# A change to a kernel

A Trainium2 kernel in Tile for eight cores. Each change is traced through the code before it is run; then its result is given, and at the end why.

## The inputs

From the reference program:

~~~python
kernel_name = 'mk_prb_d1_jaxref_r4_a6d52a'
~~~

The reference program's inputs, by name, type and shape, before any split over the cores:

~~~text
L0_attn_x: bfloat16 [1, 4096, 256]
L0_attn_Wq: bfloat16 [256, 256]
L0_attn_bq: bfloat16 [256]
L0_attn_Wk: bfloat16 [256, 256]
L0_attn_bk: bfloat16 [256]
L0_attn_Wv: bfloat16 [256, 256]
L0_attn_bv: bfloat16 [256]
L0_attn_Wo: bfloat16 [256, 256]
L0_attn_bo: bfloat16 [256]
L0_attn_gamma: bfloat16 [256]
L0_attn_beta: bfloat16 [256]
L0_attn_W1: bfloat16 [256, 1024]
L0_attn_b1: bfloat16 [1024]
L0_attn_W2: bfloat16 [1024, 256]
L0_attn_b2: bfloat16 [256]
L0_ffn_gate_w: bfloat16 [8, 256]
L0_ffn_gate_b: bfloat16 [8]
L0_ffn_up_w: bfloat16 [8, 816, 256]
L0_ffn_up_b: bfloat16 [8, 816]
L0_ffn_gp_w: bfloat16 [8, 816, 256]
L0_ffn_gp_b: bfloat16 [8, 816]
L0_ffn_down_w: bfloat16 [8, 256, 816]
L0_ffn_down_b: bfloat16 [8, 256]
~~~

## The kernel

This version passes the check below. Lines that stand in the diff are not repeated here, as marked.

~~~python
import concourse.bass as bass
from concourse import mybir
from concourse.dve_ops import TENSOR_MUL_SAT
FP = mybir.dt.float32
BF = mybir.dt.bfloat16
I32 = mybir.dt.int32
I16 = mybir.dt.int16
U32 = mybir.dt.uint32
ACT = mybir.ActivationFunctionType
ALU = mybir.AluOpType
AX = mybir.AxisListType
ENG = mybir.EngineType
NEG = -1e30
BIG = 3.0e38
def input_shard_spec():
    return {}
def kernel(tc, ins, outs):
    nc = tc.nc
    x = ins["L0_attn_x"][0]
    out = outs[0][0]
    D, T, E, F, FF = 256, 512, 8, 816, 1024
    scale = 32.0 ** -0.5
    why = "the core index is in range(8)"
# ... lines 24 to 34 stand in the diff
        lstart = nc.s_assert_within(pid_s * T - (pid_s > 0) * 64, 0, 4032, skip_runtime_bounds_check_because=why)
        rstart = nc.s_assert_within(pid_s * T + T - (pid_s > 6) * 64, 0, 4032, skip_runtime_bounds_check_because=why)
        nc.sync.dma_start(out=own[:], in_=x[bass.ds(pid_s * T, T), :].rearrange("(t p) d -> p t d", p=128))
# ... lines 38 to 168 stand in the diff
            for c0, c1 in ((0, 512), (512, 640)):
# ... lines 170 to 199 stand in the diff
        top = cp.tile([128, 4, 8], FP, name="top")
# ... lines 201 to 221 stand in the diff
        L = cp.tile([128, 2, 4, E], FP, name="L")
        i8 = iota8[:].broadcast_to([128, 4, E])
        for r in range(2):
            ir = idf[:, :, r:r + 1].broadcast_to([128, 4, E])
            nc.vector.tensor_tensor(out=M[:, r], in0=i8, in1=ir, op=ALU.is_equal)
            nc.vector.tensor_tensor(out=L[:, r], in0=i8, in1=ir, op=ALU.is_gt)
# ... lines 228 to 240 stand in the diff
        cnt = cp.tile([128, 2, E], I32, name="cnt")
        nc.vector.tensor_scalar(cnt[:, 0, :], p2[:, 0:E], 1.0, None, ALU.max)
        nc.vector.tensor_copy(cnt[:, 1, :], p2[:, E:2 * E])
        pos = cp.tile([128, 4, E], FP, name="pos")
        posl = cp.tile([128, 4, E], FP, name="posl")
        nc.vector.tensor_copy(pos[:], pos_ps)
        nc.vector.tensor_tensor(out=posl[:], in0=pos[:], in1=sel[:, 0], op=ALU.mult)
# ... lines 248 to 263 stand in the diff
                if et == ENG.PE:
                    eng.move_shape([eng.shape_register(8 + e)], [[(0, n)]])
                if et == ENG.Activation:
                    eng.move_shape([eng.shape_register(8 + e)], [[(1, n), (512, 7)]])
        def pe(ap, e):
            return ap.shape_from_register(nc.tensor.shape_register(e))
        def ac(ap, e):
            return ap.shape_from_register(nc.scalar.shape_register(e))
# ... lines 272 to 405 stand in the diff
            for c in range(4):
# ... lines 407 to 429 stand in the diff
~~~

## The check

Each version is built for the chip and then run in the instruction-level simulator with its race detector on. The run must end, and the outputs must be finite and agree with the reference within bounds. A version can fail by a data race, a semaphore race, a deadlock, NaN or inf, wrong values, a read of memory that it has not written, or a refusal by the build. The simulator fills memory that was never written with NaN and refuses most reads of bytes that still belong to an earlier tile. Tile gives a tile its slot at its first write; tiles of one tag take their slots in the order in which the code first writes them, while other ready work may be reordered; a deadlock over slots is found when the kernel is built. The race detector takes semaphore waits and drains, with what follows from them, as order. Queue order serves between TensorE's matmuls and transposes, except in the row-tile case below; on another engine it does not order a compute instruction's write after an earlier compute instruction's read, whatever the distance. It also counts as data races, when nothing orders them, two engines on one PSUM bank and 32-partition quadrant, reads included; two matmuls from different row tiles of one tiling mode into one bank and quadrant; and two Pool instructions in which different Q7 cores both read or both write the same 16 partitions, the cores being counted from each operand's start partition. A wait on an engine's compute instruction covers its earlier compute instructions. Most reads of SBUF or PSUM bytes last written under another tensor's name are refused, padding included.

## Change 1, to the kernel above

~~~diff
--- before.py
+++ after.py
@@ -24,11 +24,18 @@
     with tc.sbuf_pool(name="const", bufs=1) as cp, \
          tc.sbuf_pool(name="work", bufs=2) as wp, \
          tc.psum_pool(name="psS", bufs=2) as psS, \
+         tc.psum_pool(name="psA", bufs=2) as psA, \
          tc.psum_pool(name="psM", bufs=4) as psM:
-        def ps():
-            return psM.tile([128, 512], FP, name="mm", tag="mm")
-        def psb():
-            return psM.tile([128, 1024], BF, name="mmb", tag="mm")
+        def ps(pool=psM):
+            return pool.tile([128, 512], FP, name="mm", tag="mm")
+        def psb(pool=psM):
+            return pool.tile([128, 1024], BF, name="mmb", tag="mm")
+        ident = cp.tile([128, 128], BF, name="ident")
+        nc.gpsimd.memset(ident[:], 0.0)
+        nc.gpsimd.affine_select(out=ident[:], in_=ident[:], compare_op=ALU.not_equal, fill=1.0,
+                                base=0, pattern=[[-1, 128]], channel_multiplier=1)
+        mhalf = cp.tile([128, 8], FP, name="mhalf")
+        nc.gpsimd.memset(mhalf[:], -0.5)
         pid_s = nc.sync.partition_id()
         own = cp.tile([128, 4, D], BF, name="x_own")
         halo = cp.tile([128, D], BF, name="x_halo")
@@ -38,131 +45,130 @@
         nc.sync.dma_start(out=halo[0:64, :], in_=x[bass.ds(lstart, 64), :])
         nc.sync.dma_start(out=halo[64:128, :], in_=x[bass.ds(rstart, 64), :])
         W = {}
-        for n in ("Wk", "Wq", "Wv", "Wo"):
+        def load_w(n):
             W[n] = cp.tile([128, 2, D], BF, name=n)
             nc.sync.dma_start(out=W[n][:], in_=ins["L0_attn_" + n][:, :].rearrange("(k p) n -> p k n", p=128))
-        wq, wk, wv, wo = W["Wq"], W["Wk"], W["Wv"], W["Wo"]
+        for n in ("Wk", "Wq", "Wv"):
+            load_w(n)
         w1 = cp.tile([128, 2, FF], BF, name="w1")
         w2 = cp.tile([128, 8, D], BF, name="w2")
-        RQ, RK, RV, RG, RB, R1, RD, RGW, RGP = 0, 2, 4, 6, 8, 10, 18, 34, 50
-        brow = cp.tile([128, 128], BF, name="brow")
-        nc.gpsimd.memset(brow[:], 0.0)
-        def row(eng, at, n, src):
-            eng.dma_start(out=brow[at:at + n, :], in_=src)
         two = "(a b) -> a b"
-        row(nc.scalar, RQ, 2, ins["L0_attn_bq"][:].rearrange(two, b=128))
-        row(nc.scalar, RK, 2, ins["L0_attn_bk"][:].rearrange(two, b=128))
-        row(nc.scalar, RGW, 16, ins["L0_ffn_gate_w"][:, :].rearrange("e (k b) -> (e k) b", b=128))
-        row(nc.scalar, RV, 2, ins["L0_attn_bv"][:].rearrange(two, b=128))
-        row(nc.gpsimd, RG, 2, ins["L0_attn_gamma"][:].rearrange(two, b=128))
-        row(nc.gpsimd, RB, 2, ins["L0_attn_beta"][:].rearrange(two, b=128))
-        row(nc.gpsimd, R1, 8, ins["L0_attn_b1"][:].rearrange(two, b=128))
-        row(nc.gpsimd, RD, 16, ins["L0_ffn_down_b"][:, :].rearrange("e (k b) -> (e k) b", b=128))
-        gpb, upb = ins["L0_ffn_gp_b"], ins["L0_ffn_up_b"]
-        row(nc.gpsimd, RGP, 48, gpb[:, 0:768].rearrange("e (m b) -> e m b", b=128))
-        row(nc.gpsimd, RGP + 48, 8, gpb[:, 688:816])
-        ubr = cp.tile([128, F], BF, name="ubr")
-        nc.gpsimd.memset(ubr[:], 0.0)
-        nc.gpsimd.dma_start(out=ubr[0:E, :], in_=upb[:, :])
-        bc = cp.tile([128, 4, D], BF, name="bc")
-        for i, n in enumerate(("gamma", "beta", "b2", "bo")):
-            nc.gpsimd.dma_start(out=bc[:, i, :], in_=ins["L0_attn_" + n][None, :].broadcast_to([128, D]))
+        RQ, RK, RV, RGW, NA = 0, 2, 4, 6, 22
+        rowa = cp.tile([NA, 128], BF, name="rowa")
+        for at, n, src in ((RGW, 16, ins["L0_ffn_gate_w"][:, :].rearrange("e (k b) -> (e k) b", b=128)),
+                           (RK, 2, ins["L0_attn_bk"][:].rearrange(two, b=128)),
+                           (RQ, 2, ins["L0_attn_bq"][:].rearrange(two, b=128)),
+                           (RV, 2, ins["L0_attn_bv"][:].rearrange(two, b=128))):
+            nc.scalar.dma_start(out=rowa[at:at + n, :], in_=src)
         gbb = cp.tile([128, 1, E], BF, name="gbb")
         nc.scalar.dma_start(out=gbb[:, 0, :], in_=ins["L0_ffn_gate_b"][None, :].broadcast_to([128, E]))
         gT, uT, dT = [], [], []
+        dL = cp.tile([128, E, D], BF, name="dL")
         for e in range(E):
             g = cp.tile([128, 2, F], BF, name=f"gT{e}")
             u = cp.tile([128, 2, F], BF, name=f"uT{e}")
-            d = cp.tile([128, 7, D], BF, name=f"dT{e}")
+            d = cp.tile([128, 6, D], BF, name=f"dT{e}")
             nc.sync.dma_start_transpose(out=g[:], in_=ins["L0_ffn_gp_w"][e])
             nc.sync.dma_start_transpose(out=u[:], in_=ins["L0_ffn_up_w"][e])
-            nc.sync.dma_start_transpose(out=d[:, 0:6, :], in_=ins["L0_ffn_down_w"][e][:, 0:768])
-            nc.sync.dma_start_transpose(out=d[:, 6:7, :], in_=ins["L0_ffn_down_w"][e][:, 688:816])
-            nc.gpsimd.memset(d[0:80, 6, :], 0.0)
+            if e == 0:
+                load_w("Wo")
+                nc.sync.dma_start_transpose(out=dL[:].rearrange("p e d -> p (e d)").rearrange("p (o n) -> p o n", o=1),
+                                            in_=ins["L0_ffn_down_w"][:, :, 688:816].rearrange("e d f -> (e d) f"))
+            nc.sync.dma_start_transpose(out=d[:], in_=ins["L0_ffn_down_w"][e][:, 0:768])
             gT.append(g); uT.append(u); dT.append(d)
-            if e == 0:
+            if e == 1:
                 nc.sync.dma_start(out=w1[:], in_=ins["L0_attn_W1"][:, :].rearrange("(k p) n -> p k n", p=128))
                 nc.sync.dma_start(out=w2[:], in_=ins["L0_attn_W2"][:, :].rearrange("(k p) n -> p k n", p=128))
-        ident = cp.tile([128, 128], BF, name="ident")
-        nc.gpsimd.memset(ident[:], 0.0)
-        nc.gpsimd.affine_select(out=ident[:], in_=ident[:], compare_op=ALU.not_equal, fill=1.0,
-                                base=0, pattern=[[-1, 128]], channel_multiplier=1)
+        wq, wk, wv, wo = W["Wq"], W["Wk"], W["Wv"], W["Wo"]
+        def down_w(e, m, k):
+            return dT[e][:, m, k * 128:(k + 1) * 128] if m < 6 else dL[:, e, k * 128:(k + 1) * 128]
         ones = cp.tile([128, 128], BF, name="ones")
-        nc.gpsimd.memset(ones[:], 1.0)
+        nc.vector.memset(ones[:], 1.0)
         zero = cp.tile([128, 128], BF, name="zero")
-        nc.gpsimd.memset(zero[:], 0.0)
-        mhalf = cp.tile([128, 8], FP, name="mhalf")
-        nc.gpsimd.memset(mhalf[:], -0.5)
+        nc.vector.memset(zero[:], 0.0)
         tri = cp.tile([128, 128], BF, name="tri")
-        nc.gpsimd.memset(tri[:], 1.0)
-        nc.gpsimd.affine_select(out=tri[:], in_=tri[:], compare_op=ALU.is_ge, fill=0.0,
-                                base=0, pattern=[[1, 128]], channel_multiplier=-1)
+        nc.vector.memset(tri[:], 1.0)
         masks = cp.tile([128, 3, 256], BF, name="masks")
-        nc.gpsimd.memset(masks[:], 0.0)
+        nc.vector.memset(masks[:], 0.0)
+        tab = cp.tile([128, 9, 64], BF, name="tab")
+        nc.vector.memset(tab[:], 0.0)
+        nc.vector.memset(tab[:, 0, :], NEG)
+        nc.vector.memset(tab[:, 8, :], NEG)
+        last = cp.tile([128, 1], FP, name="last")
+        nc.vector.memset(last[:], 1.0)
+        nc.vector.memset(last[0:80, :], 0.0)
+        pid_v = nc.gpsimd.partition_id()
         for i in range(3):
             nc.gpsimd.affine_select(out=masks[:, i, :], in_=masks[:, i, :], compare_op=ALU.is_ge, fill=NEG,
                                     base=0, pattern=[[1, 256]], channel_multiplier=-1)
             nc.gpsimd.affine_select(out=masks[:, i, :], in_=masks[:, i, :], compare_op=ALU.is_ge, fill=NEG,
                                     base=128, pattern=[[-1, 256]], channel_multiplier=1)
-        tab = cp.tile([128, 9, 64], BF, name="tab")
-        nc.gpsimd.memset(tab[:], 0.0)
-        nc.gpsimd.memset(tab[:, 0, :], NEG)
-        nc.gpsimd.memset(tab[:, 8, :], NEG)
-        pid_v = nc.gpsimd.partition_id()
-        nc.gpsimd.tensor_tensor(out=masks[:, 0, 0:64], in0=masks[:, 0, 0:64],
-                                in1=tab[:, bass.ds(pid_v, 1), :], op=ALU.add)
-        nc.gpsimd.tensor_tensor(out=masks[:, 2, 192:256], in0=masks[:, 2, 192:256],
-                                in1=tab[:, bass.ds(pid_v + 1, 1), :], op=ALU.add)
-        iota = cp.tile([128, 1024], I16, name="iota")
-        nc.gpsimd.iota(iota[:], pattern=[[1, 1024]], base=0, channel_multiplier=0)
-        iota8 = cp.tile([128, 1, E], FP, name="iota8")
-        nc.gpsimd.iota(iota8[:], pattern=[[0, 1], [1, E]], base=0, channel_multiplier=0, allow_small_or_imprecise_dtypes=True)
-        iotap = cp.tile([128, 1], FP, name="iotap")
-        nc.gpsimd.iota(iotap[:], pattern=[[0, 1]], base=0, channel_multiplier=1, allow_small_or_imprecise_dtypes=True)
-        yT = []
-        for e in range(3):
-            yT.append(cp.tile([128, 2, 512], BF, name=f"yT{e}"))
-            nc.gpsimd.memset(yT[e][:], 0.0)
-        yT = [yT[e % 3] for e in range(E)]
+            if i == 0:
+                nc.gpsimd.tensor_tensor(out=masks[:, 0, 0:64], in0=masks[:, 0, 0:64],
+                                        in1=tab[:, bass.ds(pid_v, 1), :], op=ALU.add)
         def ln_stats(src, n, nm):
             st = wp.tile([128, n, 6], FP, name="st" + nm)
             mv = wp.tile([128, n, 2], FP, name="mv" + nm)
             for i in range(n):
                 nc.vector.bn_stats(out=st[:, i, :], in_=src(i))
+            for i in range(n):
                 nc.vector.bn_aggr(out=mv[:, i, :], in_=st[:, i, :])
             rs = wp.tile([128, n], FP, name="rs" + nm)
             nc.gpsimd.tensor_scalar(rs[:], mv[:, :, 1], 1e-5, None, ALU.add)
             nc.gpsimd.tensor_tensor(out=rs[:], in0=rs[:], in1=mhalf[:, 0:n], op=ALU.pow)
             return mv, rs
-        mv, rs = ln_stats(lambda i: own[:, i, :] if i < 4 else halo[:], 5, "1")
+        with tc.high_priority():
+            mv, rs = ln_stats(lambda i: own[:, i, :] if i < 4 else halo[:], 5, "1")
         xn = cp.tile([128, 5, D], BF, name="xn")
         for i in (4, 0, 1, 2, 3):
             src = own[:, i, :] if i < 4 else halo[:]
             nc.vector.tensor_scalar(xn[:, i, :], src, mv[:, i, 0:1], rs[:, i:i + 1], ALU.subtract, ALU.mult)
+        nc.gpsimd.tensor_tensor(out=masks[:, 2, 192:256], in0=masks[:, 2, 192:256],
+                                in1=tab[:, bass.ds(pid_v + 1, 1), :], op=ALU.add)
+        nc.gpsimd.affine_select(out=tri[:], in_=tri[:], compare_op=ALU.is_ge, fill=0.0,
+                                base=0, pattern=[[1, 128]], channel_multiplier=-1)
+        iota8 = cp.tile([128, 1, E], FP, name="iota8")
+        nc.gpsimd.iota(iota8[:], pattern=[[0, 1], [1, E]], base=0, channel_multiplier=0, allow_small_or_imprecise_dtypes=True)
+        iotap = cp.tile([128, 1], FP, name="iotap")
+        nc.gpsimd.iota(iotap[:], pattern=[[0, 1]], base=0, channel_multiplier=1, allow_small_or_imprecise_dtypes=True)
+        iota = cp.tile([128, 1024], I16, name="iota")
+        nc.gpsimd.iota(iota[:], pattern=[[1, 1024]], base=0, channel_multiplier=0)
         xT = cp.tile([128, 2, 512], BF, name="xT")
         for k in range(2):
-            p = psb()
+            p = psb(psA)
             for t in range(4):
                 nc.tensor.transpose(p[:, t * 128:(t + 1) * 128], own[:, t, k * 128:(k + 1) * 128], ident[:])
             nc.scalar.copy(xT[:, k, :], p[:, 0:512])
+        cola = cp.tile([128, NA], FP, name="cola")
+        colab = cp.tile([128, NA], BF, name="colab")
+        p = psb(psA)
+        nc.tensor.transpose(p[:, 0:NA], rowa[:], ident[0:NA, 0:NA])
+        nc.vector.tensor_copy(cola[:], p[:, 0:NA])
+        nc.vector.tensor_copy(colab[:], p[:, 0:NA])
+        qb = cp.tile([128, 2], FP, name="qb")
+        nc.vector.tensor_scalar(qb[:], cola[:, RQ:RQ + 2], scale, None, ALU.mult)
+        gwT = colab[:, RGW:RGW + 16].rearrange("p (e k) -> p k e", k=2)
+        pgate = ps(psA)
+        for t in range(4):
+            for k in range(2):
+                nc.tensor.matmul(pgate[:, t * E:(t + 1) * E], xT[:, k, t * 128:(t + 1) * 128], gwT[:, k, :],
+                                 start=k == 0, stop=k == 1)
+        for k in range(2):
+            nc.tensor.matmul(pgate[:, 32:40], ones[:], gwT[:, k, :], start=k == 0, stop=k == 1)
         xnT = cp.tile([128, 2, 640], BF, name="xnT")
         for k in range(2):
             p = psb()
+            for t in range(4):
+                nc.tensor.transpose(p[:, t * 128:(t + 1) * 128], xn[:, t, k * 128:(k + 1) * 128], ident[:])
             nc.tensor.transpose(p[:, 512:640], xn[:, 4, k * 128:(k + 1) * 128], ident[:])
-            for t in range(4):
-                nc.tensor.transpose(p[:, t * 128:(t + 1) * 128], xn[:, t, k * 128:(k + 1) * 128], ident[:])
-            nc.vector.tensor_copy(xnT[:, k, 64:576], p[:, 0:512])
-            nc.vector.tensor_copy(xnT[:, k, 0:64], p[:, 512:576])
-            nc.vector.tensor_copy(xnT[:, k, 576:640], p[:, 576:640])
-        bcol = cp.tile([128, 128], FP, name="bcol")
-        bcolb = cp.tile([128, 128], BF, name="bcolb")
-        p = psb()
-        nc.tensor.transpose(p[:, 0:128], brow[:], ident[:])
-        nc.vector.tensor_copy(bcol[:], p[:, 0:128])
-        nc.vector.tensor_copy(bcolb[:], p[:, 0:128])
-        def col(r):
-            return bcol[:, r:r + 1]
-        gwT = bcolb[:, RGW:RGW + 16].rearrange("p (e k) -> p k e", k=2)
+            if k == 0:
+                nc.vector.tensor_copy(xnT[:, k, 64:576], p[:, 0:512])
+                nc.vector.tensor_copy(xnT[:, k, 0:64], p[:, 512:576])
+                nc.vector.tensor_copy(xnT[:, k, 576:640], p[:, 576:640])
+            else:
+                nc.scalar.copy(xnT[:, k, 64:576], p[:, 0:512])
+                nc.scalar.copy(xnT[:, k, 0:64], p[:, 512:576])
+                nc.scalar.copy(xnT[:, k, 576:640], p[:, 576:640])
         qT = cp.tile([128, 2, 512], BF, name="qT")
         kT = cp.tile([128, 2, 640], BF, name="kT")
         for m in range(2):
@@ -170,30 +176,23 @@
                 p = ps()
                 for k in range(2):
                     nc.tensor.matmul(p[:, 0:c1 - c0], wk[:, k, m * 128:(m + 1) * 128], xnT[:, k, c0:c1], start=k == 0, stop=k == 1)
-                nc.scalar.activation(kT[:, m, c0:c1], p[:, 0:c1 - c0], ACT.Identity, bias=col(RK + m))
+                nc.scalar.activation(kT[:, m, c0:c1], p[:, 0:c1 - c0], ACT.Identity, bias=cola[:, RK + m:RK + m + 1])
             p = ps()
             for k in range(2):
                 nc.tensor.matmul(p[:], wq[:, k, m * 128:(m + 1) * 128], xnT[:, k, 64:576], start=k == 0, stop=k == 1)
-            nc.scalar.activation(qT[:, m, :], p[:], ACT.Identity, bias=col(RQ + m))
+            nc.scalar.activation(qT[:, m, :], p[:], ACT.Identity, bias=qb[:, m:m + 1], scale=scale)
         v = cp.tile([128, 5, 8, 33], BF, name="v")
-        nc.gpsimd.memset(v[:, :, :, 32:33], 1.0)
+        nc.vector.memset(v[:, :, :, 32:33], 1.0)
         for j in range(5):
             p = ps()
             for k in range(2):
                 nc.tensor.matmul(p[:, 0:D], xnT[:, k, j * 128:(j + 1) * 128], wv[:, k, :], start=k == 0, stop=k == 1)
-            nc.vector.tensor_copy(v[:, j, :, 0:32], p[:, 0:D].rearrange("p (h d) -> p h d", h=8))
+            nc.scalar.copy(v[:, j, :, 0:32], p[:, 0:D].rearrange("p (h d) -> p h d", h=8))
         lg = cp.tile([128, 4, E], FP, name="lg")
-        p = ps()
-        for t in range(4):
-            for k in range(2):
-                nc.tensor.matmul(p[:, t * E:(t + 1) * E], xT[:, k, t * 128:(t + 1) * 128], gwT[:, k, :],
-                                 start=k == 0, stop=k == 1)
-        for k in range(2):
-            nc.tensor.matmul(p[:, 32:40], ones[:], gwT[:, k, :], start=k == 0, stop=k == 1)
         G = cp.tile([128, 1, E], FP, name="G")
-        nc.vector.tensor_copy(G[:, 0, :], p[:, 32:40])
+        nc.vector.tensor_copy(G[:, 0, :], pgate[:, 32:40])
         nc.vector.tensor_tensor(out=lg[:], in0=G[:].broadcast_to([128, 4, E]), in1=mv[:, 0:4, 0:1].broadcast_to([128, 4, E]), op=ALU.mult)
-        nc.vector.tensor_tensor(out=lg[:], in0=p[:, 0:32].rearrange("p (t e) -> p t e", t=4), in1=lg[:], op=ALU.subtract)
+        nc.vector.tensor_tensor(out=lg[:], in0=pgate[:, 0:32].rearrange("p (t e) -> p t e", t=4), in1=lg[:], op=ALU.subtract)
         rs3 = rs[:].rearrange("p (t o) -> p t o", o=1)[:, 0:4, :]
         nc.vector.tensor_tensor(out=lg[:], in0=lg[:], in1=rs3.broadcast_to([128, 4, E]), op=ALU.mult)
         nc.vector.tensor_tensor(out=lg[:], in0=lg[:], in1=gbb[:].broadcast_to([128, 4, E]), op=ALU.add)
@@ -201,21 +200,8 @@
         idx = cp.tile([128, 4, 8], U32, name="idx")
         for t in range(4):
             nc.vector.max(out=top[:, t, :], in_=lg[:, t, :])
+        for t in range(4):
             nc.vector.max_index(idx[:, t, :], top[:, t, :], lg[:, t, :])
-        ex = cp.tile([128, 4, E], FP, name="ex")
-        nc.vector.tensor_tensor(out=ex[:], in0=top[:], in1=top[:, :, 0:1].broadcast_to([128, 4, E]), op=ALU.subtract)
-        nc.scalar.activation(ex[:], ex[:], ACT.Exp)
-        Z = cp.tile([128, 4], FP, name="Z")
-        nc.vector.tensor_reduce(out=Z[:], in_=ex[:], axis=AX.X, op=ALU.add)
-        nc.vector.scalar_tensor_tensor(Z[:], Z[:], 1e-20, ex[:, :, 0], ALU.mult, ALU.add)
-        nc.vector.tensor_tensor(out=Z[:], in0=Z[:], in1=ex[:, :, 1], op=ALU.add)
-        nc.vector.reciprocal(Z[:], Z[:])
-        meta = cp.tile([128, 2, 4, 3], BF, name="meta")
-        for r in range(2):
-            for t in range(4):
-                nc.gpsimd.memset(meta[:, r, t, 0:1], 128.0 * t)
-            nc.gpsimd.tensor_copy(meta[:, r, :, 1], iotap[:].broadcast_to([128, 4]))
-            nc.vector.tensor_tensor(out=meta[:, r, :, 2], in0=ex[:, :, r], in1=Z[:], op=ALU.mult)
         idf = cp.tile([128, 4, 2], FP, name="idf")
         nc.vector.tensor_copy(idf[:], idx[:, :, 0:2])
         M = cp.tile([128, 2, 4, E], FP, name="M")
@@ -228,13 +214,13 @@
         sel = cp.tile([128, 2, 4, E], BF, name="sel")
         nc.vector.tensor_tensor(out=sel[:, 0], in0=M[:, 0], in1=M[:, 1], op=ALU.add)
         nc.vector.tensor_tensor(out=sel[:, 1], in0=L[:, 0], in1=L[:, 1], op=ALU.add)
-        p = ps()
+        p = ps(psA)
         pos_ps = p[:, 0:32].rearrange("p (t e) -> p t e", t=4)
         nc.tensor.matmul(p[:, 0:32], tri[:], sel[:, 0].rearrange("p t e -> p (t e)"), start=True, stop=False, skip_group_check=True)
         for s in range(1, 4):
             nc.tensor.matmul(p[:, s * E:32], ones[:], sel[:, 0, 0:4 - s].rearrange("p t e -> p (t e)"),
                              start=False, stop=s == 3, skip_group_check=True)
-        p2 = ps()
+        p2 = ps(psA)
         for r in range(2):
             for t in range(4):
                 nc.tensor.matmul(p2[:, r * E:(r + 1) * E], ones[:], sel[:, r, t, :], start=t == 0, stop=t == 3)
@@ -248,16 +234,40 @@
         nc.vector.tensor_scalar(posl[:], posl[:], -1.0, None, ALU.add)
         offb = p2[:, E:2 * E].rearrange("p (o e) -> p o e", o=1).broadcast_to([128, 4, E])
         nc.vector.tensor_tensor(out=pos[:], in0=offb, in1=pos[:], op=ALU.add)
-        gp = cp.tile([128, 2, 4], FP, name="gp")
-        for r in range(2):
-            nc.vector.tensor_tensor(out=M[:, r], in0=M[:, r], in1=pos[:], op=ALU.mult)
-            nc.vector.tensor_reduce(out=gp[:, r], in_=M[:, r], axis=AX.X, op=ALU.add)
-        nc.vector.tensor_scalar(gp[:], gp[:], -1.0, None, ALU.add)
+        RG, RB, R1, RD, RGP, NB = 0, 2, 4, 12, 28, 84
+        rowb = cp.tile([NB, 128], BF, name="rowb")
+        gpb, upb = ins["L0_ffn_gp_b"], ins["L0_ffn_up_b"]
+        for at, n, src in ((RGP, 48, gpb[:, 0:768].rearrange("e (m b) -> e m b", b=128)),
+                           (RGP + 48, 8, gpb[:, 688:816]),
+                           (RD, 16, ins["L0_ffn_down_b"][:, :].rearrange("e (k b) -> (e k) b", b=128)),
+                           (R1, 8, ins["L0_attn_b1"][:].rearrange(two, b=128)),
+                           (RG, 2, ins["L0_attn_gamma"][:].rearrange(two, b=128)),
+                           (RB, 2, ins["L0_attn_beta"][:].rearrange(two, b=128))):
+            nc.gpsimd.dma_start(out=rowb[at:at + n, :], in_=src)
+        ubr = cp.tile([128, F], BF, name="ubr")
+        nc.vector.memset(ubr[:], 0.0)
+        nc.gpsimd.dma_start(out=ubr[0:E, :], in_=upb[:, :])
+        bc = cp.tile([128, 4, D], BF, name="bc")
+        for i, n in ((3, "bo"), (1, "beta"), (2, "b2"), (0, "gamma")):
+            nc.gpsimd.dma_start(out=bc[:, i, :], in_=ins["L0_attn_" + n][None, :].broadcast_to([128, D]))
+        yT = []
+        for e in range(2):
+            yT.append(cp.tile([128, 2, 512], BF, name=f"yT{e}"))
+            nc.vector.memset(yT[e][:], 0.0)
+        yT = [yT[e % 2] for e in range(E)]
+        colb = cp.tile([128, NB], FP, name="colb")
+        p = psb(psA)
+        nc.tensor.transpose(p[:, 0:NB], rowb[:], ident[0:NB, 0:NB])
+        nc.vector.tensor_copy(colb[:], p[:, 0:NB])
+        nc.vector.memset(colb[0:80, RGP + 48:RGP + 56], 0.0)
+        def col(r):
+            return colb[:, r:r + 1]
         hints = "an expert gets at most one slot per token"
-        offs = [nc.values_load(cnt[0:1, 1, e:e + 1], engines=[ENG.Pool], min_val=0, max_val=1024,
-                               skip_runtime_bounds_check_because=hints) for e in range(E)]
-        for eng, et in ((nc.tensor, ENG.PE), (nc.scalar, ENG.Activation), (nc.vector, ENG.DVE)):
-            for e in range(E):
+        offs = {}
+        def extents(e):
+            offs[e] = nc.values_load(cnt[0:1, 1, e:e + 1], engines=[ENG.Pool], min_val=0, max_val=1024,
+                                     skip_runtime_bounds_check_because=hints)
+            for eng, et in ((nc.tensor, ENG.PE), (nc.scalar, ENG.Activation), (nc.vector, ENG.DVE)):
                 n = nc.values_load(cnt[0:1, 0, e:e + 1], engines=[et], min_val=1, max_val=512,
                                    skip_runtime_bounds_check_because=hints)
                 eng.move_shape([eng.shape_register(e)], [[(1, n)]])
@@ -272,134 +282,200 @@
         def dv(ap, e):
             return ap.shape_from_register(nc.vector.shape_register(e))
         bow = cp.tile([128, D], FP, name="bow")
-        p = ps()
-        for k in range(2):
-            nc.tensor.matmul(p[:, 0:D], bcolb[:, RV + k:RV + k + 1].broadcast_to([128, 128]), wo[:, k, :], start=k == 0, stop=k == 1)
-        nc.vector.tensor_tensor(out=bow[:], in0=p[:, 0:D], in1=bc[:, 3, :], op=ALU.add)
-        nc.gpsimd.tensor_tensor(out=bc[:, 2, :], in0=bc[:, 2, :], in1=bc[:, 1, :], op=ALU.add)
         res = cp.tile([128, 4, D], FP, name="res")
         xres = cp.tile([128, 4, D], FP, name="xres")
-        for t in range(4):
-            nc.gpsimd.tensor_tensor(out=res[:, t, :], in0=xn[:, t, :], in1=bow[:], op=ALU.add)
-            nc.gpsimd.tensor_tensor(out=xres[:, t, :], in0=own[:, t, :], in1=bc[:, 2, :], op=ALU.add)
-        x1pre = cp.tile([128, 4, D], FP, name="x1pre")
+        def residuals():
+            p = ps(psA)
+            for k in range(2):
+                nc.tensor.matmul(p[:, 0:D], colab[:, RV + k:RV + k + 1].broadcast_to([128, 128]), wo[:, k, :], start=k == 0, stop=k == 1)
+            nc.vector.tensor_tensor(out=bow[:], in0=p[:, 0:D], in1=bc[:, 3, :], op=ALU.add)
+            nc.gpsimd.tensor_tensor(out=bc[:, 2, :], in0=bc[:, 2, :], in1=bc[:, 1, :], op=ALU.add)
+            for t in range(4):
+                nc.gpsimd.tensor_tensor(out=res[:, t, :], in0=xn[:, t, :], in1=bow[:], op=ALU.add)
+            for t in range(4):
+                nc.gpsimd.tensor_tensor(out=xres[:, t, :], in0=own[:, t, :], in1=bc[:, 2, :], op=ALU.add)
         z = cp.tile([128, 4, D], BF, name="z")
-        for t in range(4):
+        P, PT, oo = {}, {}, {}
+        def scores(t, bp):
             mi = 0 if t == 0 else (2 if t == 3 else 1)
-            P = wp.tile([128, 8, 256], BF, name="P")
-            mx = wp.tile([128, 2, 4], FP, name="mx")
-            for bp in range(2):
-                S = psS.tile([128, 2, 512], FP, name="S")
+            if bp == 0:
+                P[t] = wp.tile([128, 8, 256], BF, name="P")
+            mx = wp.tile([128, 2, 2], FP, name="mx")
+            S = []
+            for b in range(2):
+                S.append(psS.tile([128, 2, 256], FP, name="S"))
+                nc.tensor.matmul(S[b][:], ident[:], masks[:, mi:mi + 1, :].broadcast_to([128, 2, 256]), start=True, stop=False,
+                                 skip_group_check=True)
+            for o in range(2):
                 for b in range(2):
-                    nc.tensor.matmul(S[:, b, :], ident[:], masks[:, mi:mi + 1, :].broadcast_to([128, 2, 256]), start=True, stop=False,
+                    r = 32 * (2 * bp + b)
+                    nc.tensor.matmul(S[b][:, o, :], qT[r:r + 32, o, t * 128:(t + 1) * 128],
+                                     kT[r:r + 32, o, t * 128:t * 128 + 256], start=False, stop=True,
                                      skip_group_check=True)
+            for b in range(2):
+                nc.vector.tensor_reduce(out=mx[:, b, :], in_=S[b][:], axis=AX.X, op=ALU.max, negate=True)
                 for o in range(2):
-                    for b in range(2):
-                        r = 32 * (2 * bp + b)
-                        nc.tensor.matmul(S[:, b, o * 256:(o + 1) * 256], qT[r:r + 32, o, t * 128:(t + 1) * 128],
-                                         kT[r:r + 32, o, t * 128:t * 128 + 256], start=False, stop=True,
-                                         skip_group_check=True)
-                nc.vector.tensor_reduce(out=mx[:, bp, :], in_=S[:].rearrange("p b (o n) -> p (b o) n", o=2), axis=AX.X, op=ALU.max)
-                nc.vector.tensor_scalar(mx[:, bp, :], mx[:, bp, :], -scale, None, ALU.mult)
-                for b in range(2):
-                    for o in range(2):
-                        nc.scalar.activation(P[:, o * 4 + 2 * bp + b, :], S[:, b, o * 256:(o + 1) * 256], ACT.Exp,
-                                             bias=mx[:, bp, b * 2 + o:b * 2 + o + 1], scale=scale)
-            PT = wp.tile([128, 2, 8, 128], BF, name="PT")
+                    nc.scalar.activation(P[t][:, o * 4 + 2 * bp + b, :], S[b][:, o, :], ACT.Exp, bias=mx[:, b, o:o + 1])
+        def flip(t):
+            PT[t] = wp.tile([128, 2, 8, 128], BF, name="PT")
             for kt in range(2):
-                p = psb()
+                p = psb(psA)
                 for h in range(8):
-                    nc.tensor.transpose(p[:, h * 128:(h + 1) * 128], P[:, h, kt * 128:(kt + 1) * 128], ident[:])
-                nc.vector.tensor_copy(PT[:, kt, :, :], p[:].rearrange("p (h q) -> p h q", h=8))
-            O = ps()
+                    nc.tensor.transpose(p[:, h * 128:(h + 1) * 128], P[t][:, h, kt * 128:(kt + 1) * 128], ident[:])
+                nc.vector.tensor_copy(PT[t][:, kt, :, :], p[:].rearrange("p (h q) -> p h q", h=8))
+        def pv(t):
+            O = ps(psA)
             for h in range(8):
                 for kt in range(2):
-                    nc.tensor.matmul(O[:, h * 33:(h + 1) * 33], PT[:, kt, h, :], v[:, t + kt, h, :],
+                    nc.tensor.matmul(O[:, h * 33:(h + 1) * 33], PT[t][:, kt, h, :], v[:, t + kt, h, :],
                                      start=kt == 0, stop=kt == 1)
             Ov = O[:, 0:264].rearrange("p (h d) -> p h d", h=8)
             rc = wp.tile([128, 8, 1], FP, name="rc")
             nc.vector.reciprocal(rc[:], Ov[:, :, 32:33])
-            o = wp.tile([128, 8, 32], BF, name="o")
-            nc.vector.tensor_tensor(out=o[:], in0=Ov[:, :, 0:32], in1=rc[:].broadcast_to([128, 8, 32]), op=ALU.mult)
+            oo[t] = wp.tile([128, 8, 32], BF, name="o")
+            nc.vector.tensor_tensor(out=oo[t][:], in0=Ov[:, :, 0:32], in1=rc[:].broadcast_to([128, 8, 32]), op=ALU.mult)
+        def proj(t):
             oT = wp.tile([128, 2, 128], BF, name="oT")
-            p = psb()
-            of = o[:].rearrange("p h d -> p (h d)")
+            p = psb(psA)
+            of = oo[t][:].rearrange("p h d -> p (h d)")
             for k in range(2):
                 nc.tensor.transpose(p[:, k * 128:(k + 1) * 128], of[:, k * 128:(k + 1) * 128], ident[:])
             nc.vector.tensor_copy(oT[:], p[:, 0:256].rearrange("p (k q) -> p k q", k=2))
-            p = ps()
+            p = ps(psA)
             for k in range(2):
                 nc.tensor.matmul(p[:, 0:D], oT[:, k, :], wo[:, k, :], start=k == 0, stop=k == 1)
-            nc.vector.tensor_tensor(out=x1pre[:, t, :], in0=p[:, 0:D], in1=res[:, t, :], op=ALU.add)
-            mv2, rs2 = ln_stats(lambda i: x1pre[:, t, :], 1, "2")
-            nc.vector.tensor_scalar(z[:, t, :], x1pre[:, t, :], mv2[:, 0, 0:1], rs2[:, 0:1], ALU.subtract, ALU.mult)
+            x1pre = wp.tile([128, D], FP, name="x1pre")
+            nc.vector.tensor_tensor(out=x1pre[:], in0=p[:, 0:D], in1=res[:, t, :], op=ALU.add)
+            mv2, rs2 = ln_stats(lambda i: x1pre[:], 1, "2")
+            nc.vector.tensor_scalar(z[:, t, :], x1pre[:], mv2[:, 0, 0:1], rs2[:, 0:1], ALU.subtract, ALU.mult)
             x1 = wp.tile([128, D], FP, name="x1")
             nc.gpsimd.tensor_tensor(out=x1[:], in0=z[:, t, :], in1=bc[:, 0, :], op=ALU.mult)
             nc.gpsimd.tensor_tensor(out=xres[:, t, :], in0=x1[:], in1=xres[:, t, :], op=ALU.add)
         x1T = cp.tile([128, 2, 512], BF, name="x1T", tag="xT")
-        for k in range(2):
-            p = psb()
+        hT = cp.tile([128, 8, 512], BF, name="hT")
+        def ffn_in(k):
+            p = psb(psA)
             for t in range(4):
                 nc.tensor.transpose(p[:, t * 128:(t + 1) * 128], z[:, t, k * 128:(k + 1) * 128], ident[:])
             nc.vector.tensor_scalar(x1T[:, k, :], p[:, 0:512], col(RG + k), col(RB + k), ALU.mult, ALU.add)
-        hT = cp.tile([128, 8, 512], BF, name="hT")
-        for m in range(8):
-            p = ps()
+        def ffn_up(m):
+            p = psS.tile([128, 512], FP, name="S")
             for k in range(2):
                 nc.tensor.matmul(p[:], w1[:, k, m * 128:(m + 1) * 128], x1T[:, k, :], start=k == 0, stop=k == 1)
             nc.scalar.activation(hT[:, m, :], p[:], ACT.Gelu, bias=col(R1 + m))
-        for t in range(4):
-            p = ps()
+        def ffn_down(t):
+            p = ps(psA)
             for k in range(8):
                 nc.tensor.matmul(p[:, 0:D], hT[:, k, t * 128:(t + 1) * 128], w2[:, k, :], start=k == 0, stop=k == 7)
             nc.vector.tensor_tensor(out=xres[:, t, :], in0=p[:, 0:D], in1=xres[:, t, :], op=ALU.add)
         Yp = cp.tile([128, 2, 1536], BF, name="Yp")
-        for e in range(E):
+        xg, hh = {}, {}
+        def gather(e):
+            extents(e)
             Pe = wp.tile([128, 4, 512], BF, name="Pe")
             for t in range(4):
                 nc.vector.tensor_scalar(dv(Pe[:, t, :], e), dv(iota[:, 0:512], e), posl[:, t, e:e + 1], None, ALU.is_equal)
-            xg = wp.tile([128, 2, 512], BF, name="xg")
+            xg[e] = wp.tile([128, 2, 512], BF, name="xg")
             for k in range(2):
                 p = ps()
                 for t in range(4):
                     nc.tensor.matmul(pe(p[:], e), xn[:, t, k * 128:(k + 1) * 128], pe(Pe[:, t, :], e), start=t == 0, stop=t == 3)
-                nc.scalar.activation(ac(xg[:, k, :], e), ac(p[:], e), ACT.Copy)
-            hh = wp.tile([128, 7, 512], BF, name="hh")
-            for m in range(7):
-                c0 = m * 128 if m < 6 else 688
-                pg, pu = ps(), ps()
-                for k in range(2):
-                    nc.tensor.matmul(pe(pg[:], e), gT[e][:, k, c0:c0 + 128], pe(xg[:, k, :], e), start=k == 0, stop=k == 1)
-                gs = wp.tile([128, 512], BF, name="gs", bufs=3)
-                r = RGP + (e * 6 + m if m < 6 else 48 + e)
-                nc.scalar.activation(ac(gs[:], e), ac(pg[:], e), ACT.Identity, bias=col(r))
-                nc.tensor.matmul(pe(pu[:], e), ubr[:, c0:c0 + 128], pe(ident[:, e:e + 1].broadcast_to([128, 512]), 8 + e) if False else
-                                 ident[:, e:e + 1].broadcast_to([128, 512]).shape_from_register(nc.tensor.shape_register(8 + e)), start=True, stop=False)
-                for k in range(2):
-                    nc.tensor.matmul(pe(pu[:], e), uT[e][:, k, c0:c0 + 128], pe(xg[:, k, :], e), start=False, stop=k == 1)
-                nc.vector.custom_op(TENSOR_MUL_SAT, out=dv(hh[:, m, :], e), in0=dv(pu[:], e), in1=dv(gs[:], e), s0=BIG, s1=-BIG)
-            nc.scalar.activation(ac(hh[:], 8 + e), ac(hh[:], 8 + e), ACT.Silu)
+                nc.scalar.activation(ac(xg[e][:, k, :], e), ac(p[:], e), ACT.Copy)
+            hh[e] = wp.tile([128, 7, 512], BF, name="hh")
+        def glu(e, m):
+            c0 = m * 128 if m < 6 else 688
+            pg, pu = ps(), ps()
+            for k in range(2):
+                nc.tensor.matmul(pe(pg[:], e), gT[e][:, k, c0:c0 + 128], pe(xg[e][:, k, :], e), start=k == 0, stop=k == 1)
+            gs = wp.tile([128, 512], BF, name="gs", bufs=3)
+            if m < 6:
+                nc.scalar.activation(ac(gs[:], e), ac(pg[:], e), ACT.Identity, bias=col(RGP + e * 6 + m))
+            else:
+                nc.scalar.activation(ac(gs[:], e), ac(pg[:], e), ACT.Identity, bias=col(RGP + 48 + e), scale=last[:])
+            nc.tensor.matmul(pe(pu[:], e), ubr[:, c0:c0 + 128],
+                             ident[:, e:e + 1].broadcast_to([128, 512]).shape_from_register(nc.tensor.shape_register(8 + e)),
+                             start=True, stop=False)
+            for k in range(2):
+                nc.tensor.matmul(pe(pu[:], e), uT[e][:, k, c0:c0 + 128], pe(xg[e][:, k, :], e), start=False, stop=k == 1)
+            nc.vector.custom_op(TENSOR_MUL_SAT, out=dv(hh[e][:, m, :], e), in0=dv(pu[:], e), in1=dv(gs[:], e), s0=BIG, s1=-BIG)
+        def silu(e):
+            nc.scalar.activation(ac(hh[e][:], 8 + e), ac(hh[e][:], 8 + e), ACT.Silu)
+        def down(e):
             for k in range(2):
                 p = ps()
                 for m in range(7):
-                    nc.tensor.matmul(pe(p[:], e), dT[e][:, m, k * 128:(k + 1) * 128], pe(hh[:, m, :], e), start=m == 0, stop=m == 6)
+                    nc.tensor.matmul(pe(p[:], e), down_w(e, m, k), pe(hh[e][:, m, :], e), start=m == 0, stop=m == 6)
                 nc.vector.tensor_scalar(dv(yT[e][:, k, :], e), dv(p[:], e), col(RD + 2 * e + k), None, ALU.add)
             nc.gpsimd.tensor_copy(Yp[:, :, bass.ds(offs[e], 512)], yT[e][:])
-        pm = ps()
-        nc.tensor.matmul(pm[:, 0:32], zero[:], ident[:, 0:32], start=True, stop=False, skip_group_check=True)
-        for r in range(2):
-            for t in range(4):
-                P2 = wp.tile([128, 1024], BF, name="P2", tag="Pe")
-                nc.vector.tensor_scalar(P2[:], iota[:], gp[:, r, t:t + 1], None, ALU.is_equal)
-                for c in range(8):
-                    nc.tensor.matmul(pm[:, c * 4:c * 4 + 3], P2[:, c * 128:(c + 1) * 128], meta[:, r, t, :],
-                                     start=False, stop=(r, t) == (1, 3), skip_group_check=True)
+        meta = cp.tile([128, 2, 4, 3], BF, name="meta")
+        gp = cp.tile([128, 2, 4], FP, name="gp")
         ms = cp.tile([128, 8, 4], FP, name="ms")
-        nc.vector.tensor_copy(ms[:, :, 0:3], pm[:, 0:32].rearrange("p (c f) -> p c f", c=8)[:, :, 0:3])
-        nc.vector.tensor_tensor(out=ms[:, :, 3], in0=ms[:, :, 0], in1=ms[:, :, 1], op=ALU.add)
-        C = cp.tile([128, 8, 512], BF, name="C", tag="hT")
-        for c in range(8):
-            nc.vector.tensor_scalar(C[:, c, :], iota[:, 0:512], ms[:, c, 3:4], ms[:, c, 2:3], ALU.is_equal, ALU.mult)
+        C = []
+        def weights():
+            ex = cp.tile([128, 4, E], FP, name="ex")
+            nc.vector.tensor_tensor(out=ex[:], in0=top[:], in1=top[:, :, 0:1].broadcast_to([128, 4, E]), op=ALU.subtract)
+            nc.scalar.activation(ex[:], ex[:], ACT.Exp)
+            Z = cp.tile([128, 4], FP, name="Z")
+            nc.vector.tensor_reduce(out=Z[:], in_=ex[:], axis=AX.X, op=ALU.add)
+            nc.vector.scalar_tensor_tensor(Z[:], Z[:], 1e-20, ex[:, :, 0], ALU.mult, ALU.add)
+            nc.vector.tensor_tensor(out=Z[:], in0=Z[:], in1=ex[:, :, 1], op=ALU.add)
+            nc.vector.reciprocal(Z[:], Z[:])
+            for t in range(4):
+                nc.vector.memset(meta[:, :, t, 0:1], 128.0 * t)
+            for r in range(2):
+                nc.vector.tensor_copy(meta[:, r, :, 1], iotap[:].broadcast_to([128, 4]))
+                nc.vector.tensor_tensor(out=meta[:, r, :, 2], in0=ex[:, :, r], in1=Z[:], op=ALU.mult)
+            for r in range(2):
+                nc.vector.tensor_tensor(out=M[:, r], in0=M[:, r], in1=pos[:], op=ALU.mult)
+                nc.vector.tensor_reduce(out=gp[:, r], in_=M[:, r], axis=AX.X, op=ALU.add)
+            nc.vector.tensor_scalar(gp[:], gp[:], -1.0, None, ALU.add)
+        pm = {}
+        def slots(i):
+            if i == 0:
+                pm[0] = ps(psA)
+                nc.tensor.matmul(pm[0][:, 0:32], zero[:], ident[:, 0:32], start=True, stop=False, skip_group_check=True)
+            r, t = i // 4, i % 4
+            P2 = wp.tile([128, 1024], BF, name="P2", tag="Pe")
+            nc.vector.tensor_scalar(P2[:], iota[:], gp[:, r, t:t + 1], None, ALU.is_equal)
+            for c in range(8):
+                nc.tensor.matmul(pm[0][:, c * 4:c * 4 + 3], P2[:, c * 128:(c + 1) * 128], meta[:, r, t, :],
+                                 start=False, stop=i == 7, skip_group_check=True)
+            if i == 7:
+                nc.vector.tensor_copy(ms[:, :, 0:3], pm[0][:, 0:32].rearrange("p (c f) -> p c f", c=8)[:, :, 0:3])
+                nc.vector.tensor_tensor(out=ms[:, :, 3], in0=ms[:, :, 0], in1=ms[:, :, 1], op=ALU.add)
+        def spread(c):
+            if c % 4 == 0:
+                C.append(wp.tile([128, 4, 512], BF, name="C", tag="P"))
+            nc.vector.tensor_scalar(C[c // 4][:, c % 4, :], iota[:, 0:512], ms[:, c, 3:4], ms[:, c, 2:3], ALU.is_equal, ALU.mult)
+        def seq(*steps):
+            return list(steps)
+        def merge(a, b):
+            na, nb = len(a), len(b)
+            i = j = 0
+            while i < na or j < nb:
+                if j >= nb or (i < na and i * nb <= j * na):
+                    a[i](); i += 1
+                else:
+                    b[j](); j += 1
+        def expert_in(e):
+            return [lambda: gather(e)] + [lambda m=m: glu(e, m) for m in range(7)]
+        scores(0, 0)
+        scores(0, 1)
+        residuals()
+        merge([lambda: scores(1, 0), lambda: flip(0), lambda: scores(1, 1), lambda: pv(0), lambda: proj(0),
+               lambda: scores(2, 0), lambda: flip(1), lambda: weights(), lambda: pv(1), lambda: proj(1)],
+              expert_in(0) + expert_in(1))
+        merge([lambda: scores(2, 1), lambda: flip(2), lambda: pv(2), lambda: proj(2)],
+              [lambda: silu(0), lambda: silu(1), lambda: gather(2), lambda: down(0), lambda: glu(2, 0), lambda: glu(2, 1), lambda: down(1)])
+        merge([lambda: scores(3, 0), lambda: scores(3, 1), lambda: flip(3), lambda: pv(3), lambda: proj(3)],
+              [lambda m=m: glu(2, m) for m in range(2, 7)] + expert_in(3))
+        merge([lambda: silu(2), lambda: silu(3)] + expert_in(4) + [lambda: down(2), lambda: down(3)],
+              [lambda k=k: ffn_in(k) for k in range(2)] + [lambda m=m: ffn_up(m) for m in range(8)])
+        merge([lambda: silu(4)] + expert_in(5) + [lambda: down(4), lambda: silu(5)],
+              [lambda t=t: ffn_down(t) for t in range(4)] + [lambda i=i: slots(i) for i in range(8)])
+        merge(expert_in(6) + [lambda: down(5), lambda: silu(6)] + expert_in(7) + [lambda: down(6), lambda: silu(7)],
+              [lambda c=c: spread(c) for c in range(8)])
+        down(7)
         yn = [cp.tile([128, 4, D], BF, name="yna", tag="qT"), cp.tile([128, 4, D], BF, name="ynb", tag="z")]
         for h in range(2):
             p = psb()
@@ -407,23 +483,23 @@
                 for k in range(2):
                     nc.tensor.transpose(p[:, (c * 2 + k) * 128:(c * 2 + k + 1) * 128],
                                         Yp[:, k, (h * 4 + c) * 128:(h * 4 + c + 1) * 128], ident[:])
-            pv = p[:].rearrange("p (c d) -> p c d", c=4)
+            pvw = p[:].rearrange("p (c d) -> p c d", c=4)
             if h == 0:
-                nc.vector.tensor_copy(yn[0][:], pv)
+                nc.vector.tensor_copy(yn[0][:], pvw)
             else:
-                nc.scalar.copy(yn[1][:], pv)
+                nc.scalar.copy(yn[1][:], pvw)
         fin = cp.tile([128, 4, D], BF, name="fin")
         for t in range(4):
             p = ps()
             for c in range(8):
-                nc.tensor.matmul(p[:, 0:D], C[:, c, t * 128:(t + 1) * 128], yn[c // 4][:, c % 4, :], start=c == 0, stop=c == 7)
+                nc.tensor.matmul(p[:, 0:D], C[c // 4][:, c % 4, t * 128:(t + 1) * 128], yn[c // 4][:, c % 4, :], start=c == 0, stop=c == 7)
             nc.vector.tensor_tensor(out=fin[:, t, :], in0=p[:, 0:D], in1=xres[:, t, :], op=ALU.add)
-        every = [cp.tile([128, 8, D], BF, name=f"every{t}", tag=g) for t, g in enumerate(("w1", "w2", "res", "x1pre"))]
-        with tc.collective(replica_groups=[list(range(8))], shared_outs=[v[:] for v in every], sems=1) as cc:
-            (recv,) = cc.sems
-            for t in range(4):
-                cc.remote_dma_broadcast_einops(every[t][:], fin[:, t, :], remote_sem=recv, repeat="R p f -> S p R f")
-            cc.wait_inc(recv, 64, acquire=[v[:] for v in every])
+        every = [wp.tile([128, 8, D], BF, name=f"every{t}", tag="PT") for t in range(2)] + \
+                [cp.tile([128, 8, D], BF, name=f"every{t}", tag=g) for t, g in ((2, "w1"), (3, "w2"))]
         ov = out[:, :].rearrange("(r t p) d -> t p r d", t=4, p=128)
-        for t in range(4):
-            nc.sync.dma_start(out=ov[t], in_=every[t][:])
+        with tc.collective(replica_groups=[list(range(8))], shared_outs=[a[:] for a in every], sems=4) as cc:
+            for t in range(4):
+                cc.remote_dma_broadcast_einops(every[t][:], fin[:, t, :], remote_sem=cc.sems[t], repeat="R p f -> S p R f")
+            for t in range(4):
+                cc.wait_inc(cc.sems[t], 16, acquire=[every[t][:]])
+                nc.sync.dma_start(out=ov[t], in_=every[t][:])
~~~

### Trace

1. The diff in order.
   - Pools: `psA` (bufs=2) is new. `ps`/`psb` take a pool argument, tag "mm". `ident` and `mhalf` move up.
   - Loads: `brow` splits into `rowa` (22 rows) and later `rowb` (84 rows). `dT[e]` shrinks from 7 to 6 chunks, and `dL` holds the last chunk for all experts.
   - Constants: many memsets move from Pool to VectorE. `last`, a 0/1 column, is new.
   - `pgate` is computed early in `psA`. `qb` and `scale=scale` fold the score scale into `qT`.
   - `colb`, `bc`, `ubr` load later. `yT` goes from 3 buffers to 2.
   - Attention becomes `scores`, `flip`, `pv`, `proj`, with S now two tiles [128,2,256].
   - Expert work becomes `gather`, `glu`, `silu`, `down`, with `xg` and `hh` as dicts. `merge` interleaves these lists.
   - `C` takes tag "P", `every` takes tags "PT", "w1", "w2", and the collective has four semaphores.

2. PSUM space. Each S tile is 2*256*4 = 2048 bytes, one bank, and psS has 2. psA has 2 and psM has 4, so 8 banks of 8. `ffn_up` takes [128,512] FP32 under tag "S", also one bank. It fits exactly.

3. Row tiles in `scores`. Does one bank receive two row tiles? `S[b]` gets r = 32*(2*bp+b) for o = 0 and o = 1. For bp=0, S[0] sees only r=0 and S[1] only r=32; for bp=1, 64 and 96. The mask matmul is a full 128-row one and opens the group with `start=True`, which clears the bank's written bits, and its values are then added to. One row tile per S tile, so no conflict within one.

4. The last chunk. Columns 688..815 repeat 688..767 in partitions 0..79. Previously those down-weight rows were zeroed. Now `scale=last[:]` is 0 on 0..79 and `nc.vector.memset(colb[0:80, RGP + 48:RGP + 56], 0.0)` zeroes the bias, so `gs` is 0, the product is 0, and Silu of 0 is 0. The repeated rows add nothing. `dL` has 8*256 = 2048 source rows of 128 columns, and `down_w` indexes e and k consistently.

5. Score scaling. `qT` = scale*(q) + scale*bias through `qb`; `mx` is negated by `negate=True`; Exp then uses scale 1. The values match the earlier form, since the mask value stays hugely negative.

6. psA slots. `pgate` is held across the projections, which use psM, and is read by the `lg` lines before `p = ps(psA)` for `pos_ps`. `p2` is read last by `offb`, ahead of the `colb` transpose. `pm[0]` is held through `slots(0..7)`, but its list puts the four `ffn_down` steps first. No psA tile is asked for while both slots are held by later readers.

7. `yT` with two buffers. `down(e)` runs in order 0..7 and each full copy into `Yp` at `offs[e]` overwrites the earlier expert's tail. `memset` makes the tail finite. Ordering of write and copy is a tracked dependency on the named tile. This closes.

8. Work-pool slots of `hh`. `hh[e] = wp.tile([128, 7, 512], BF, name="hh")` has the pool's bufs=2. The first write is the `custom_op` of `glu(e, 0)`; the last read is the matmuls of `down(e)`. How many are live at each first write?
   - First merge: hh[0], hh[1] written; both slots held.
   - Second merge: `gather(2)`, `down(0)`, `glu(2, 0)`. hh[0] is freed before hh[2]. Then `down(1)`.
   - Third merge: `glu(2, 2..6)`, then `expert_in(3)`: hh[3] takes the slot of hh[1]. Live: hh[2], hh[3].
   - Fourth merge, first list: `[lambda: silu(2), lambda: silu(3)] + expert_in(4) + [lambda: down(2), lambda: down(3)]`. `merge` keeps each list's own order, so `glu(4, 0)` to `glu(4, 6)` all come before `down(2)`.
   Thus hh[4] asks for a slot while both are held by tiles whose readers stand later in the code.

9. Can `down(2)` be moved ahead, since ready work may be reordered? Its matmuls write `p = ps()`, a psM tile of tag "mm" with 4 slots, and tiles of one tag are first written in code order. Before that tile stand the two of `gather(4)` and the 14 `pg`/`pu` tiles of `glu(4, 0..6)`.
   - m=0: pg is read by the Identity activation into `gs` and freed; pu is held, since its reader is the `custom_op` writing hh[4], which has no slot.
   - m=1, m=2: the same. Three pu and three `gs` tiles (`bufs=3`) are held.
   - m=3: the fourth `gs` has no slot, as its predecessors are read only by the blocked custom_ops. pg(3) therefore keeps the fourth psM bank, and pu(3) finds none.
   `down(2)`'s tile comes after eight or more unwritten "mm" tiles, so it cannot be written. hh[2] is not released, and the cycle is complete: hh[4] waits for down(2), down(2) waits for psM order, psM waits for the custom_op on hh[4].

10. Remaining merges. Fifth: hh[5] takes the slot freed by `down(3)`. Sixth: hh[6] follows `down(4)`, and hh[7] follows `down(5)` in the list. Only the fourth merge goes over the limit.

11. Tail. `C` tiles are 4*512*2 = 4096 bytes, equal to `P`; `every` is 8*256*2 = 4096, equal to `PT`, `w1` and `w2`. Earlier holders have finished by then. The semaphore wait goes from 64 for four broadcasts to 16 for each of four semaphores, which agrees.

12. Weighing. Arithmetic, banks and the collective close. The slot cycle over `hh`, `gs` and tag "mm" in the fourth merge follows from code order alone, on every schedule, and would be met when the kernel is built. The forecast is a deadlock over slots.

Verdict before the run: it deadlocks (chance of passing: 5 in 100).

### Result

The version deadlocked.

~~~text
concourse.bass_interp.DeadlockException: Deadlock detected!
Tile hh_1434 (needed by I-1448, InstCustomDveAnt from kernel.py::400) is waiting for a slot of tag 'hh' (without tag= or offset=, a tile's tag is its name) of pool 'work' (bufs=2); all of that tag's slots are held by hh_1006, hh_1237.
Tile mm_1478 (needed by I-1483, InstMatmult from kernel.py::395) is waiting for a slot of tag 'mm' (without tag= or offset=, a tile's tag is its name) of pool 'psM' (bufs=4); all of that tag's slots are held by mm_1440, mm_1454, mm_1468, mm_1477.
Tile gs_1481 (needed by I-1482, InstActivation from kernel.py::392) is waiting for a slot of tag 'gs' (without tag= or offset=, a tile's tag is its name) of pool 'work' (bufs=3); all of that tag's slots are held by gs_1443, gs_1457, gs_1471.
Tile Pe_2016 (needed by I-2017, InstTensorScalarPtr from kernel.py::377) is waiting for a slot of tag 'Pe' (without tag= or offset=, a tile's tag is its name) of pool 'work' (bufs=2); all of that tag's slots are held by Pe_1627, Pe_1871.
If the tiles on a line above must be live at the same time, raise bufs= for their tag or give some of them another tag.
Core 0, ins I-1484, InstMatmult from kernel.py::399 deadlocked waiting for instruction I-1483, InstMatmult from kernel.py::395 to start in instruction I-1484
Core 0, ins I-1485, InstMatmult from kernel.py::399 deadlocked waiting for instruction I-1484, InstMatmult from kernel.py::399 to start in instruction I-1485
Core 0, ins I-1486, InstCustomDveAnt from kernel.py::400 deadlocked waiting for instruction I-1485, InstMatmult from kernel.py::399 to complete in instruction I-1486
Core 0, ins I-1486, InstCustomDveAnt from kernel.py::400 deadlocked waiting for instruction I-1482, InstActivation from kernel.py::392 to complete in instruction I-1486
Core 0, ins I-1493, InstMatmult from kernel.py::389 deadlocked waiting for instruction I-1483, InstMatmult from kernel.py::395 to start in instruction I-1493
[cut]
~~~

## Trying a fix

Steps 8 and 9 found it: hh_1434 is hh[4], held out by hh_1006 and hh_1237, hh[2] and hh[3]; mm_1478 and gs_1481 are the psM and gs waits of `glu(4, 3)`. `down(2)` must precede `glu(4, 0)` in code, as `down(0)` precedes `glu(2, 0)`.

~~~diff
--- before.py
+++ after.py
@@ -470,5 +470,5 @@
         merge([lambda: scores(3, 0), lambda: scores(3, 1), lambda: flip(3), lambda: pv(3), lambda: proj(3)],
               [lambda m=m: glu(2, m) for m in range(2, 7)] + expert_in(3))
-        merge([lambda: silu(2), lambda: silu(3)] + expert_in(4) + [lambda: down(2), lambda: down(3)],
+        merge([lambda: silu(2), lambda: silu(3), lambda: gather(4), lambda: down(2)] + [lambda m=m: glu(4, m) for m in range(7)] + [lambda: down(3)],
               [lambda k=k: ffn_in(k) for k in range(2)] + [lambda m=m: ffn_up(m) for m in range(8)])
         merge([lambda: silu(4)] + expert_in(5) + [lambda: down(4), lambda: silu(5)],
~~~

hh[2] now has its last reader before hh[4] is first written, and `down(3)` still precedes hh[5]. No tile is added, the list keeps 12 entries, and the other merges keep at most two hh tiles live. Every reused tag then has a free slot in code order. The risk left is a fault the deadlock hid: the one large transpose into `dL`, the SBUF total, or the four-semaphore collective. Chance of passing: 82 in 100.

The patched version passed the check.

The pass confirms that moving `down(2)` ahead of `glu(4, 0)` breaks the cycle, and no second fault appeared; the patched version was not run on a chip. It cures the fault and keeps the interleaving. Given up is the chance to order `glu(4, 0)` to `glu(4, 6)` before `down(2)`. "must precede" is too strong: a third `hh` slot would break this cycle too, but only if other tiles gave up SBUF space for its 7,168 bytes, which do not fit beside them as they stand. No other merge needs mending.

## Why change 1 failed

The rule is the check's own: a tile gets its slot at its first write, and tiles of one tag are first written in code order, so a releasing reader that itself needs a later tile of an exhausted tag cannot be moved ahead. Before the change these lines were safe, because the loop over `e` read each `hh` in its down matmuls before the next expert's first write.

On a chip. The build stops while the instructions are being ordered, so no program exists and nothing reaches a chip.

The trace in hindsight. Steps 8 and 9 decided it. Step 6 holds: `merge` keeps all four `ffn_down` steps before `slots(0)`, and `pgate` is read by the `lg` lines, on which `sel` and so the first write of the `pos_ps` tile depend.

Step 9's "eight or more unwritten" is false: after the fourth `pu` come the six tiles of `glu(4, 4)` to `glu(4, 6)`, so seven unwritten tiles precede the first of `down(2)`. The cycle holds all the same. The patched version keeps the slot counts and moves only `down(2)`.

To carry over. When steps are interleaved by hand, count for each tag, in SBUF and in PSUM, how many tiles are still to be read at each new first write. Where all slots are held by tiles whose readers stand later in the code, check whether the releasing reader, or anything it waits for, needs a later tile of an exhausted tag.
